# A change to a kernel

A Trainium2 kernel in raw Bass. Each change is traced through the code before it is run; then its result is given, and at the end why.

## The inputs

From the reference program:

~~~python
kernel_name = 'mk_seq_postln_d1_jaxref_r8_55fa6e'
~~~

The reference program's inputs, by name, type and shape:

~~~text
L0_attn_h_t: float32 [1, 2048, 128]
L0_attn_W_DQ: float32 [128, 32]
L0_attn_b_DQ: float32 [32]
L0_attn_W_UQ: float32 [32, 1024]
L0_attn_b_UQ: float32 [1024]
L0_attn_W_DKV: float32 [128, 32]
L0_attn_b_DKV: float32 [32]
L0_attn_W_UK: float32 [32, 1024]
L0_attn_b_UK: float32 [1024]
L0_attn_W_UV: float32 [32, 1024]
L0_attn_b_UV: float32 [1024]
L0_attn_W_QR: float32 [32, 256]
L0_attn_b_QR: float32 [256]
L0_attn_W_KR: float32 [128, 32]
L0_attn_b_KR: float32 [32]
L0_attn_W_O: float32 [1024, 128]
L0_attn_b_O: float32 [128]
L0_ffn_w_gate: int32 [384, 128]
L0_ffn_w_up: int32 [384, 128]
L0_ffn_w_down: int32 [128, 384]
~~~

## The kernel

This version passes the check below. Parts that the changes do not touch are left out, as marked.

~~~python
import numpy as np
import concourse.bass as bass
from concourse import mybir
from contextlib import ExitStack
F32 = mybir.dt.float32
F32R = mybir.dt.float32r
I32 = mybir.dt.int32
BF16 = mybir.dt.bfloat16
ALU = mybir.AluOpType
ACT = mybir.ActivationFunctionType
AX = mybir.AxisListType
def attention_ffn(nc, x, xT, latw, qw, wqr4, vw, bo, ffw, out, HEADS):
    P = 128
    S = x.shape[0]
    D = x.shape[1]
    R = wqr4.shape[2]
    FEAT = 2 * R
    QB = 512
    NJ = S // QB
    NB = HEADS * NJ
    QT = QB // P
    KT = S // P
    STEPS = KT // 2
    HALF = S // 2
    UNITS = 2 * QT
    AHEAD = UNITS + 3
    LO_AT = {3: 1, 5: 3, 7: 5, 0: 7}
    POOL_STEPS = (2, 4, 5)
    HI, SUM, LO, SUM2 = 0, R, 2 * R, 3 * R
    CR = SUM2 + 1
    DEN = D
    OC = D + 2
    H = ffw.shape[1] // 3
    HT = H // P
    SCALE = 1.0 / float(np.sqrt(P + R))
    WSCALE = float(np.float32(1.0 / 127.0))
    EPS = 1e-5
    assert UNITS == STEPS and D == P and x.shape[1] == P
    ctx = ExitStack()
    with ctx:
        def sb(name, shape, dt=F32):
            return ctx.enter_context(nc.sbuf_tensor(name, shape, dt))
        def ps(name, shape):
            return ctx.enter_context(nc.psum_tensor(name, shape, F32))
        def sem(name):
            return ctx.enter_context(nc.semaphore(name))
        xT_sb = sb("xT_sb", [P, S])
        resid = sb("resid", [P, KT, D])
        bo_sb = sb("bo_sb", [P, D])
# ... lines 50 to 58 left out
        wlat_sb, blat_sb = views(latw_sb, (2, 4 * R),
                                 (2,))
        qw_sb = sb("qw_sb", list(qw.shape))
        uq4_sb, ukb_sb, buq_sb, qbias = views(
            qw_sb, (HEADS, 4 * R),
            (HEADS, R + 1),
            (HEADS,),
            (HEADS,))
        vw_sb = sb("vw_sb", list(vw.shape))
        uv2_sb, wo_sb = views(vw_sb, (HEADS, CR),
# ... lines 69 to 76 stand in the diff
        mhalf = sb("mhalf", [P, KT])
        k_hi2 = sb("k_hi2", [P, S], F32R)
        k_lo2 = sb("k_lo2", [P, S], F32R)
        k_lo1 = sb("k_lo1", [FEAT + 2, S], F32R)
        cq_hl = sb("cq_hl", [P, S], F32R)
        vals = sb("vals", [P, KT, P], F32R)
        vals_b = sb("vals_b", [P, KT, FEAT], BF16)
        wqf = sb("wqf", [P, HEADS, FEAT])
        wq = sb("wq", [P, HEADS, FEAT], F32R)
        wq_now = sb("wq_now", [P, 2 * FEAT], F32R)
        qb_now = sb("qb_now", [P, 1])
        uwf = sb("uwf", [P, HEADS])
        uw = sb("uw", [P, HEADS], F32R)
        uconst = sb("uconst", [P, HEADS])
        u = sb("u", [P, HEADS * KT])
        ub = sb("ub", [P, HEADS])
        wvof = sb("wvof", [CR, HEADS, OC])
        wvo_hi = sb("wvo_hi", [CR, HEADS, OC], F32R)
        wvo_lo = sb("wvo_lo", [CR, HEADS, OC], F32R)
        q_hl = [sb(f"q_hl{j}", [P, QB], F32R) for j in range(NJ)]
        q_hm = [sb(f"q_hm{j}", [FEAT + 2, QB], F32R) for j in range(NJ)]
        mx_part = [sb(f"mx_part{j}", [P, QT, 4]) for j in range(2)]
        mx = sb("mx", [P, QT])
        mxu = sb("mxu", [P, QT])
        shift = sb("shift", [P, QT])
        shift_hl = sb("shift_hl", [P, QT, 2], F32R)
        NPH = 4
        p_hi = [sb(f"p_hi{n}", [P, 2 * QB], F32R) for n in range(NPH)]
# ... lines 105 to 112 stand in the diff
        ctx_ps = ps("ctx_ps", [P, QB])
        misc = ps("misc", [P, QB])
        outp = misc[:, :].rearrange("p (t c) -> p t c", t=2)
        stats = sb("stats", [P, KT, 6])
# ... lines 117 to 121 left out
        h_f = sb("h_f", [P, HT, QB])
        hidden_hi = (k_hi2, k_lo2)
        h_hi = [t[:, 0:HT * QB].rearrange("p (k q) -> p k q", k=HT) for t in hidden_hi]
        h_lo_sb = sb("h_lo_sb", [P, 2, HT, QB], F32R)
        h_lo = [h_lo_sb[:, n] for n in range(2)]
        sil = sb("sil", [P, HT, QB])
# ... lines 128 to 130 left out
        in_r = sem("in_r")
        in_v = sem("in_v")
        in_x = sem("in_x")
        in_f = sem("in_f")
        const = sem("const")
        ident_ok = sem("ident_ok")
        pool_r = sem("pool_r")
        pe_k = sem("pe_k")
        act_k = sem("act_k")
        dve_k = sem("dve_k")
        lo1_ok = sem("lo1_ok")
        pe_c = sem("pe_c")
# ... lines 143 to 145 left out
        act_w = sem("act_w")
        dve_w = sem("dve_w")
        u_ok = sem("u_ok")
        wvo_ok = sem("wvo_ok")
        wq_ok = sem("wq_ok")
# ... lines 151 to 154 left out
        unit_max = sem("unit_max")
# ... lines 156 to 161 left out
        pf_ok = sem("pf_ok")
        plo_dve = sem("plo_dve")
        plo_pool = sem("plo_pool")
# ... lines 165 to 170 stand in the diff
        added = sem("added")
        ffw_ok = sem("ffw_ok")
        ln = sem("ln")
        pool_ln = sem("pool_ln")
        x1T_ps = sem("x1T_ps")
        x1T_ok = sem("x1T_ok")
        x1lo_ok = sem("x1lo_ok")
        gate_ok = sem("gate_ok")
        up_ok = sem("up_ok")
        sil_ok = sem("sil_ok")
# ... lines 181 to 187 stand in the diff
        resid_v = x.rearrange("(t p) d -> p t d", p=P)
        out_v = out.rearrange("(t p) d -> p t d", p=P)
        def chunk(c):
            return slice(c * QB, (c + 1) * QB)
        def blocks(eng, body):
            body(0, 0)
            with eng.Fori(0, HEADS - 1) as t:
                for c in range(1, NJ + 1):
                    body(t, c)
            for c in range(NB - NJ + 1, NB):
                body(HEADS - 1, c - NB + NJ)
        def is_block(t, c):
            return not isinstance(t, int) or 0 <= NJ * t + c < NB
        def is_first(t, c):
            return isinstance(t, int) and NJ * t + c == 0
        def is_last(t):
            return isinstance(t, int) and t == HEADS - 1
        def nth(t, c):
            return t * NJ + c
# ... lines 207 to 210 left out
        def wait_lo(eng, t, c, s):
            c, s = c + s // STEPS, s % STEPS
            pool = len([k for k in POOL_STEPS if k <= s])
            n = len(POOL_STEPS)
            if s in POOL_STEPS:
                eng.wait_ge(plo_pool, t * (NJ * n) + (c * n + pool))
# ... lines 217 to 221 left out
        def first_use(t, c):
            return c == 1 and not isinstance(t, int)
        def step_index(t, c, s):
            return NJ * STEPS * t + c * STEPS + s if isinstance(t, int) else STEPS * NJ
        def head_of(t, c):
            return t + c // NJ
        def gate_t(k):
# ... lines 229 to 243 stand in the diff
        def _(sp):
            sp.dma_start(latw_sb[:, :], latw).then_inc(in_k, 16)
            for c in range(NJ):
                sp.dma_start(xT_sb[:, chunk(c)], xT[:, chunk(c)]).then_inc(in_t[c], 16)
                if c == 1:
                    sp.dma_start(qw_sb[:, :], qw).then_inc(in_q, 16)
                    sp.dma_start(wqf[:, :, R:FEAT], wqr4).then_inc(in_r, 16)
            sp.dma_start(resid[:, :, :], resid_v).then_inc(in_x, 16)
# ... lines 252 to 254 left out
            for j in range(NJ):
                sp.wait_ge(ln, (NJ + j + 1) * LN_ALL)
                sp.dma_start(out_v[:, j * QT:(j + 1) * QT, :], resid[:, j * QT:(j + 1) * QT, :]).then_inc(out_ok, 16)
            sp.wait_ge(out_ok, 16 * NJ)
        @block.gpsimd
        def _(pool):
            nc.gpsimd.memset(ones[:, :], 1.0).then_inc(const, 1)
            nc.gpsimd.memset(ident[:, :], 0.0).then_inc(const, 1)
            nc.gpsimd.memset(mhalf[:, :], -0.5).then_inc(const, 1)
            nc.gpsimd.memset(vals[:, :, SUM:LO].bitcast(F32), 0.0).then_inc(const, 1)
# ... lines 265 to 278 stand in the diff
                return t[:, :].rearrange("p (n c) -> p n c", n=2)
            pool.wait_ge(dve_w, DVE_W_ALL)
            nc.gpsimd.tensor_copy(twice(wq_now), wq[:, 0:1, :].to_broadcast([P, 2, FEAT])).then_inc(wq_ok, 1)
            pool.wait_ge(act_w, 5)
            pool.wait_ge(in_q, 16)
            nc.gpsimd.tensor_copy(qb_now[:, :], qbias[:, 0:1]).then_inc(wq_ok, 1)
            pool.wait_ge(in_x, 32)
            nc.gpsimd.tensor_tensor(resid[:, :, :], resid[:, :, :],
                                    bo_sb[:, :].unsqueeze(1).to_broadcast([P, KT, D]), ALU.add).then_inc(pool_r, 1)
# ... lines 288 to 290 left out
            nc.gpsimd.tensor_copy(wf_hi[:, :], wffn[:, :]).then_inc(ffw_ok, 1)
            pool.wait_ge(ffw_ok, 2)
            nc.gpsimd.tensor_tensor(wf_lo[:, :], wffn[:, :], wf_hi[:, :], ALU.subtract).then_inc(ffw_ok, 1)
            def rsqrt(n):
                cols = slice((n % NJ) * QT, (n % NJ + 1) * QT)
                pool.wait_ge(ln, n * LN_ALL + LN_VAR)
# ... lines 297 to 304 stand in the diff
                            wait_used(pool, t, c, s)
                        nc.gpsimd.tensor_tensor(p_lo[s % NPH][:, :], p_f[s % NPF][:, :], p_hi[s % NPH][:, :],
                                                ALU.subtract).then_inc(plo_pool, 1)
                    if s == STEPS - 2 and is_first(t, c):
                        pool.wait_ge(act_w, ACT_W_ALL)
                        nc.gpsimd.tensor_copy(wvo_hi[:, :, :], wvof[:, :, :]).then_inc(wvo_ok, 1)
                        pool.wait_ge(wvo_ok, 1)
                        nc.gpsimd.tensor_tensor(wvo_lo[:, :, :], wvof[:, :, :], wvo_hi[:, :, :],
                                                ALU.subtract).then_inc(wvo_ok, 1)
                    if s == STEPS - 2 and c == 1 and not isinstance(t, int):
                        pool.wait_ge(qlo_ok, t * NJ + NJ)
                        nc.gpsimd.tensor_copy(twice(wq_now),
                                              wq[:, bass.ds(t + 1, 1), :].to_broadcast([P, 2, FEAT])).then_inc(wq_ok, 1)
                        nc.gpsimd.tensor_copy(qb_now[:, :], qbias[:, bass.ds(t + 1, 1)]).then_inc(wq_ok, 1)
# ... lines 319 to 337 stand in the diff
                src = score[c // 2][:, (c % 2) * QB:(c % 2 + 1) * QB]
                nc.scalar.activation(k_hi2[:, chunk(c)], src, ACT.Identity, bias=blat_sb[:, 1:2]).then_inc(act_k, 1)
            def latent_queries(c):
                act.wait_ge(pe_c, c + 1)
                src = mscore[:, (c % 2) * QB:(c % 2 + 1) * QB]
                nc.scalar.activation(cq_hl[:, chunk(c)], src, ACT.Identity, bias=blat_sb[:, 0:1]).then_inc(act_c, 1)
            for c in range(NJ):
                if c < 2:
                    latent_queries(c)
                if c == 2:
                    act.wait_ge(pe_w, 1)
                    wqp = misc[:, 0:HEADS * (R + 1)].rearrange("p (h c) -> p h c", h=HEADS)
                    nc.scalar.copy(wqf[:, :, 0:R], wqp[:, :, 0:R]).then_inc(act_w, 1)
                    nc.scalar.copy(uwf[:, :], wqp[:, :, R]).then_inc(act_w, 1)
                    act.wait_ge(pe_w, 2)
                    act.wait_ge(in_q, 16)
                    for r in range(2):
                        nc.scalar.copy(qbias[FEAT * r:FEAT * r + R, :], ctx_ps[0:R, 0:HEADS]).then_inc(act_w, 1)
                    nc.scalar.copy(uconst[:, :], ctx_ps[:, HEADS:2 * HEADS]).then_inc(act_w, 1)
                keys(c)
            def queries(t, c):
                j = c % NJ
                act.wait_ge(proj_ok, nth(t, c) + 1)
                nc.scalar.activation(q_hl[j][:, :], misc[:, :], ACT.Identity, bias=qb_now[:, 0:1]).then_inc(qhi_ok, 1)
                nc.scalar.activation(q_hm[j][0:FEAT, :], misc[0:FEAT, :], ACT.Identity, bias=qb_now[0:FEAT, 0:1]).then_inc(qhi_ok, 1)
            def shift_row(t, c):
                act.wait_ge(row_ok, nth(t, c) + 1)
# ... lines 365 to 374 stand in the diff
                act.wait_ge(pe_w, 3 + n)
                vp = ctx_ps[:, :].rearrange("p (t c) -> p t c", t=KT // 2)
                kt = slice(n * KT // 2, (n + 1) * KT // 2)
                nc.scalar.copy(vals[:, kt, HI:HI + R], vp[:, :, 0:R]).then_inc(act_w, 1)
                nc.scalar.copy(vals[:, kt, LO:LO + R], vp[:, :, R:2 * R]).then_inc(act_w, 1)
                nc.scalar.copy(vals_b[:, kt, 0:R], vp[:, :, 0:R]).then_inc(act_w, 1)
            act.wait_ge(dve_k, NJ)
            for c in range(NJ):
                nc.scalar.copy(k_lo1[0:FEAT, chunk(c)], k_lo2[0:FEAT, chunk(c)]).then_inc(lo1_ok, 1)
            shift_row(0, 0)
            def output_weights(n):
                act.wait_ge(pe_w, 6 + n)
                nc.scalar.copy(wvof[:, n * HH:(n + 1) * HH, 0:D],
                               misc[0:CR, :].rearrange("p (h d) -> p h d", h=HH)).then_inc(act_w, 1)
            def body(t, c):
                for s in range(STEPS):
                    if s == 1 and not (isinstance(t, int) and NJ * t + c == 0):
                        context(t, c - 1)
                    act.wait_ge(score_ok, nstep(t, c, s) + 1)
                    if step_index(t, c, s) >= NPH:
                        act.wait_ge(pvhi_ok, nstep(t, c, s) - (NPH - 1))
# ... lines 396 to 401 stand in the diff
                        output_weights(s - 3)
                    if s == 6 and is_block(t, c + 1):
                        shift_row(t, c + 1)
                    if s == STEPS - 1 and is_last(t):
                        transposed(c - 1)
            def transposed(j):
                act.wait_ge(x1T_ps, j + 1)
# ... lines 409 to 429 stand in the diff
                dve.wait_ge(act_k, c + 1)
                src = score[c // 2][:, (c % 2) * QB:(c % 2 + 1) * QB]
                nc.vector.scalar_tensor_tensor(out=k_lo2[:, chunk(c)], in0=src, scalar=blat_sb[:, 1:2],
                                               in1=k_hi2[:, chunk(c)], op0=ALU.add, op1=ALU.subtract).then_inc(dve_k, 1)
            def latent_queries(c):
                dve.wait_ge(act_c, c + 1)
                src = mscore[:, (c % 2) * QB:(c % 2 + 1) * QB]
                nc.vector.scalar_tensor_tensor(out=cq_hl[lo, chunk(c)], in0=src[lo, :], scalar=blat_sb[lo, 0:1],
                                               in1=cq_hl[lo, chunk(c)], op0=ALU.add, op1=ALU.subtract).then_inc(dve_c, 1)
            dve.wait_ge(in_k, 16)
            for c in range(NJ):
                if c < 2:
                    latent_queries(c)
                if c == 1:
                    dve.wait_ge(in_q, 16)
                    nc.vector.tensor_tensor(ub[:, :], buq_sb[:, :], ukb_sb[:, :, R], ALU.mult).then_inc(u_ok, 1)
                if c == 2:
                    dve.wait_ge(act_w, 2)
# ... lines 448 to 451 left out
                    for r in (1, 3):
                        part = slice(R * r, R * (r + 1))
                        nc.vector.tensor_tensor(wq[part, :, :], wqf[part, :, :], wq[part, :, :], ALU.subtract).then_inc(dve_w, 1)
                        nc.vector.tensor_tensor(uw[part, :], uwf[part, :], uw[part, :], ALU.subtract).then_inc(dve_w, 1)
                keys(c)
            def queries(t, c):
                j = c % NJ
                dve.wait_ge(qhi_ok, nth(t, c) * 2 + 2)
                nc.vector.scalar_tensor_tensor(out=q_hl[j][lo, :], in0=misc[lo, :], scalar=qb_now[lo, 0:1], in1=q_hl[j][lo, :],
                                               op0=ALU.add, op1=ALU.subtract).then_inc(qlo_ok, 1)
            def unit(t, c, k, src=mscore):
                for i in range(2):
                    col = (k % 2) * 2 + i
                    dve.wait_ge(unit_ok, nhalf(t, c, k, i) + 1)
                    nc.vector.reduce_max(mx_part[(c + k // UNITS) % 2][:, k % UNITS // 2, col:col + 1],
                                         src[:, i * QB:(i + 1) * QB], AX.X).then_inc(unit_max, 1)
            def shifts(t, c):
                j, b = c % NJ, nth(t, c)
                off = head_of(t, c) * KT + j * QT
                uj = u[:, off:off + QT] if isinstance(off, int) else u[:, bass.ds(off, QT)]
                dve.wait_ge(unit_max, nhalf(t, c, UNITS, 0))
                nc.vector.reduce_max(mx[:, :], mx_part[c % 2][:, :, :], AX.X).then_inc(mchain, 1)
                dve.wait_ge(mchain, b * 4 + 1)
                nc.vector.tensor_tensor(mxu[:, :], mx[:, :], uj, ALU.add).then_inc(mchain, 1)
                dve.wait_ge(mchain, b * 4 + 2)
                nc.vector.tensor_tensor(shift[:, :], uj, mxu[:, :], ALU.subtract).then_inc(mchain, 1)
# ... lines 478 to 480 left out
                nc.vector.tensor_tensor(shift_hl[:, :, 1], shift[:, :], shift_hl[:, :, 0], ALU.subtract).then_inc(shift_ok, 1)
            def add_context(t, c, half):
                j, n = c % NJ, nth(t, c) * 2 + half
                dve.wait_ge(outp_ok, n + 1)
                rd = rden[:, 2 * half:2 * half + 2]
                nc.vector.reciprocal(rd, outp[:, :, DEN]).then_inc(den_ok, 1)
                dve.wait_ge(den_ok, n + 1)
                for i in range(2):
                    tile = j * QT + 2 * half + i
# ... lines 490 to 500 stand in the diff
                    dve.wait_ge(pe_w, 5)
                    nc.vector.tensor_tensor(u[:, :].rearrange("p (h t) -> p h t", h=HEADS),
                                            ctx_ps[:, 0:KT * HEADS].rearrange("p (t h) -> p h t", h=HEADS),
                                            uconst[:, :].unsqueeze(2).to_broadcast([P, HEADS, KT]), ALU.add).then_inc(u_ok, 1)
# ... lines 505 to 508 left out
            def body(t, c):
                for s in range(STEPS):
                    if s == 5 and is_block(t, c + 1):
                        shifts(t, c + 1)
                    k = s + AHEAD
                    if is_block(t, c + k // UNITS):
                        unit(t, c, k)
                    if s not in POOL_STEPS:
# ... lines 517 to 519 left out
                        nc.vector.tensor_tensor(p_lo[s % NPH][:, :], p_f[s % NPF][:, :], p_hi[s % NPH][:, :],
                                                ALU.subtract).then_inc(plo_dve, 1)
                    if s == 2 and is_block(t, c + 2):
                        queries(t, c + 2)
                    if s == 0 and not (isinstance(t, int) and NJ * t + c == 0):
                        context(t, c - 1)
                    if s in (3, 4) and not (isinstance(t, int) and NJ * t + c == 0):
                        add_context(t, c - 1, s - 3)
                    if s == STEPS - 1 and is_last(t):
                        transposed(c - 1)
                    if s == 5 and is_last(t):
                        dve.wait_ge(added, nth(t, c) * QT)
                        statistics(c - 1)
                    if s == 6 and is_last(t):
# ... lines 534 to 540 stand in the diff
            def statistics(n):
# ... lines 542 to 547 stand in the diff
            def normalise(n):
                j = n % NJ
                dve.wait_ge(pool_ln, 2 * n + 2)
# ... lines 551 to 588 stand in the diff
            pe.wait_ge(in_k, 16)
            for c in range(NJ):
                if c == 2:
                    pe.wait_ge(in_q, 16)
                    for h in range(HEADS):
                        last = nc.tensor.matmul(misc[:, h * (R + 1):(h + 1) * (R + 1)],
                                                uq4_sb[:, h, :], ukb_sb[:, h, :],
                                                start=True, stop=True)
                    last.then_inc(pe_w, 1)
                    for h in range(HEADS):
                        nc.tensor.matmul(ctx_ps[0:R, h:h + 1], ukb_sb[:, h, 0:R], buq_sb[:, h:h + 1], start=True, stop=True)
                    pe.wait_ge(u_ok, 1)
                    pe.wait_ge(const, CONST_ALL)
                    nc.tensor.matmul(ctx_ps[:, HEADS:2 * HEADS], ones[:, :], ub[:, :], start=True, stop=True).then_inc(pe_w, 1)
                pe.wait_ge(in_t[c], 16)
                if c < 2:
                    latent_queries(c)
                nc.tensor.matmul(score[c // 2][:, (c % 2) * QB:(c % 2 + 1) * QB], wlat_sb[:, 1, :], xT_sb[:, chunk(c)],
                                 start=True, stop=True).then_inc(pe_k, 1)
            pe.wait_ge(dve_c, 2)
            for c in range(2, NJ):
                latent_queries(c)
            def project(t, c):
                if c % NJ == 0:
                    pe.wait_ge(wq_ok, head_of(t, c) * 2 + 2)
# ... lines 614 to 621 left out
            def rows(t, c):
                pe.wait_ge(shift_ok, nth(t, c) + 1)
                for q in range(QT):
                    last = nc.tensor.matmul(misc[0:2, q * P:(q + 1) * P], shift_hl[:, q, :], ident_r[:, :],
                                            start=True, stop=True)
                last.then_inc(row_ok, 1)
            def scores(j, s):
                for a in range(2):
# ... lines 630 to 632 left out
                    last = nc.tensor.matmul(o, k_lo1[:, kt], q_hm[j][:, :], start=False, stop=True)
                last.then_inc(score_ok, 1)
            def contract(t, c, s):
                k = s % STEPS
                pe.wait_ge(phi_ok, nstep(t, c, s) + 1)
                for a in range(2):
                    last = nc.tensor.matmul(ctx_ps[:, :], vals[:, 2 * k + a, :], p_hi[k % NPH][:, a * QB:(a + 1) * QB],
                                            start=(k == 0 and a == 0), stop=False)
                last.then_inc(pvhi_ok, 1)
            def contract_lo(t, c, s):
# ... lines 643 to 645 left out
                for kk in (k - 1, k):
                    for a in range(2):
                        last = nc.tensor.matmul(ctx_ps[FEAT * a:FEAT * (a + 1), :], vals_b[:, 2 * kk + a, :],
                                                p_lo[kk % NPH][:, a * QB:(a + 1) * QB],
                                                start=False, stop=(kk == STEPS - 1))
                last.then_inc(pvlo_ok, 1)
            def project_context(t, c, half):
                hd = head_of(t, c)
                w_hi, w_lo = (w[:, hd, :] if isinstance(hd, int) else
                              w[:, bass.ds(hd, 1), :].rearrange("p a d -> p (a d)") for w in (wvo_hi, wvo_lo))
# ... lines 656 to 664 stand in the diff
                    o = (t % (KT // 2)) * 2 * R
                    nc.tensor.matmul(ctx_ps[:, o:o + R], k_hi2[0:R, t * P:(t + 1) * P], ident_r[0:R, 0:R],
                                     start=True, stop=True)
                    last = nc.tensor.matmul(ctx_ps[:, o + R:o + 2 * R], k_lo2[0:R, t * P:(t + 1) * P], ident_r[0:R, 0:R],
                                            start=True, stop=True)
                last.then_inc(pe_w, 1)
            def output_weights(n):
                for h in range(HH):
                    last = nc.tensor.matmul(misc[0:CR, h * D:(h + 1) * D], uv2_sb[:, n * HH + h, :],
                                            wo_sb[:, n * HH + h, :], start=True, stop=True)
# ... lines 675 to 680 stand in the diff
                if n == UNITS:
                    pe.wait_ge(qlo_ok, 2)
# ... lines 683 to 690 stand in the diff
                    values(0)
                if n == 2:
                    pe.wait_ge(dve_c, 2)
                    project(0, 1)
                if n == 3:
                    pe.wait_ge(act_w, 8)
                    values(1)
                if n == 5:
                    pe.wait_ge(dve_c, NJ)
                    pe.wait_ge(act_w, 11)
                    for t in range(KT):
# ... lines 702 to 711 stand in the diff
                first = isinstance(t, int) and NJ * t + c == 0
                for s in range(STEPS):
                    k = s + AHEAD
                    if s == 2 and is_block(t, c + 2):
                        pe.wait_ge(row_in, nth(t, c) + 1)
                        project(t, c + 2)
                    if s == 6 and is_block(t, c + 1):
                        if first:
                            pe.wait_ge(act_w, ACT_W_ALL)
                        else:
                            pe.wait_ge(added, nth(t, c) * QT)
                        rows(t, c + 1)
                    if is_block(t, c + k // UNITS):
                        if k % UNITS == 0:
                            pe.wait_ge(qlo_ok, nth(t, c + k // UNITS) + 1)
                        for i in range(2):
                            pe.wait_ge(unit_max, nhalf(t, c, k, i) - 1)
                            half_unit((c + k // UNITS) % NJ, k % UNITS, i)
                    nxt = c + (s + 1) // STEPS
# ... lines 731 to 742 stand in the diff
                            contract_lo(t, cc, LO_AT[s])
                    if s == 3 and first:
# ... lines 745 to 747 left out
                    if s == 4 and first:
                        pe.wait_ge(act_w, ACT_W_ALL - 1)
                        output_weights(1)
                    if s in (3, 4) and not first:
                        if s == 3:
                            pe.wait_ge(ctxlo_ok, nth(t, c))
                            if first_use(t, c):
                                pe.wait_ge(wvo_ok, 2)
                            if is_last(t) and c >= 2:
                                pe.wait_ge(x1lo_ok, c - 1)
                            elif is_block(t, c + 2):
                                pe.wait_ge(qlo_ok, nth(t, c + 2) + 1)
                            else:
                                pe.wait_ge(row_in, nth(t, c) + 1)
                        else:
                            pe.wait_ge(added, nth(t, c - 1) * QT + 2)
                        project_context(t, c - 1, s - 3)
                    if s == STEPS - 1 and is_last(t):
                        if is_block(t, c + 1):
                            pe.wait_ge(row_in, nth(t, c) + 2)
                        transpose(c - 1)
            def transpose(j):
                pe.wait_ge(ln, (j + 1) * LN_ALL)
                for q in range(QT):
                    last = nc.tensor.transpose(misc[:, q * P:(q + 1) * P], resid[:, j * QT + q, :], ident[:, :])
                last.then_inc(x1T_ps, 1)
# ... lines 774 to 789 stand in the diff
                        w = slice(off + k * P, off + (k + 1) * P)
                        nc.tensor.matmul(dst, wf_hi[:, w], x1_hi[:, chunk(j)], start=True, stop=False)
# ... lines 792 to 813 stand in the diff
def kernel(**inputs):
    import concourse.bacc as bacc
# ... lines 816 to 822 left out
    def cat(*parts):
        return np.concatenate(parts, axis=-1)
# ... lines 825 to 830 left out
    def load(*parts):
        return np.concatenate([p.reshape(p.shape[0], -1) for p in parts], axis=1)
# ... lines 833 to 855 left out
~~~

## The check

Each version is built for the chip and then run in the instruction-level simulator with its race detector on. The run must end, and the outputs must be finite and agree with the reference within bounds. A version can fail by a data race, a semaphore race, a deadlock, NaN or inf, wrong values, a read of memory that it has not written, or a refusal by the build. The simulator fills memory that was never written with NaN and refuses most reads of bytes that still belong to an earlier tile.

## Change 1, to the kernel above

~~~diff
--- before.py
+++ after.py
@@ -69,8 +69,8 @@
                               (HEADS, D))
         wint = sb("wint", [P, 2 * H + HT * D], I32)
         wffn = sb("wffn", [P, 2 * H + HT * D])
-        wf_hi = sb("wf_hi", [P, 2 * H + HT * D], F32R)
-        wf_lo = sb("wf_lo", [P, 2 * H + HT * D], F32R)
+        wf_hl = sb("wf_hl", [P, 2, 2 * H + HT * D], F32R)
+        wf_hi, wf_lo = wf_hl[:, 0], wf_hl[:, 1]
         ident = sb("ident", [P, P])
         ident_r = sb("ident_r", [P, P], F32R)
         ones = sb("ones", [P, P])
@@ -105,8 +105,9 @@
         p_lo = [sb(f"p_lo{n}", [P, 2 * QB], BF16) for n in range(NPH)]
         NPF = 4
         p_f = [sb(f"p_f{n}", [P, 2 * QB]) for n in range(NPF)]
-        ctx_hi = sb("ctx_hi", [CR, QB], F32R)
-        ctx_lo = sb("ctx_lo", [CR, QB], F32R)
+        ctx_low = sb("ctx_low", [R + 1, QB])
+        ctx_f = sb("ctx_f", [R + 1, QB])
+        ctx_hl = sb("ctx_hl", [CR, QB], F32R)
         rden = sb("rden", [P, QT])
         score = [ps(f"score{n}", [P, 2 * QB]) for n in range(2)]
         mscore = ps("mscore", [P, HALF])
@@ -165,6 +166,8 @@
         pvhi_ok = sem("pvhi_ok")
         pvlo_ok = sem("pvlo_ok")
         ctx_ok = sem("ctx_ok")
+        ctxsum_ok = sem("ctxsum_ok")
+        ctxhi_ok = sem("ctxhi_ok")
         ctxlo_ok = sem("ctxlo_ok")
         outp_ok = sem("outp_ok")
         den_ok = sem("den_ok")
@@ -181,7 +184,9 @@
         h_ok = sem("h_ok")
         hhi_ok = sem("hhi_ok")
         hlo_ok = sem("hlo_ok")
+        hlo_last = sem("hlo_last")
         down_ok = sem("down_ok")
+        y_hi = sem("y_hi")
         y_ok = sem("y_ok")
         out_ok = sem("out_ok")
         block = ctx.enter_context(nc.Block())
@@ -229,15 +234,22 @@
             return (score[0][:, 0:QB], score[0][:, QB:2 * QB], score[1][:, 0:QB])[k]
         def up_t(k):
             return (score[1][:, QB:2 * QB], mscore[:, 0:QB], mscore[:, QB:2 * QB])[k]
-        def down_t(j):
-            return ctx_ps[:, :]
-        EARLY = [score[0], score[1], mscore]
-        early = [EARLY[n % len(EARLY)] for n in range(AHEAD)]
+        def down_t(q):
+            return (ctx_ps, misc)[q // 2][:, (q % 2) * 2 * D:(q % 2 + 1) * 2 * D].rearrange("p (n d) -> p n d", n=2)
+        EARLY = (0, 1, 2, 0, 1, 2, 0, 1, 2, 1, 2)
+        early = [(score[0], score[1], mscore)[n] for n in EARLY]
+        def early_before(n):
+            return max([m for m in range(n) if EARLY[m] == EARLY[n]], default=None)
         WARM = 8
+        WARM_SPLIT = 10
+        NORM_AT = 1
+        CTX_HI_AT = 1
+        LAST_IN = (2, 1)
+        WARM_HIDDEN = 10
         HH = HEADS // 2
         DVE_W_ALL = 6
         ACT_W_ALL = 13
-        CONST_ALL = 12
+        CONST_ALL = 13
         LN_VAR = 2 * QT
         LN_ALL = LN_VAR + QT
         @block.sync
@@ -265,14 +277,15 @@
             nc.gpsimd.memset(vals[:, :, SUM2:P].bitcast(F32), 0.0).then_inc(const, 1)
             nc.gpsimd.memset(vals_b[:, :, SUM:FEAT], 0.0).then_inc(const, 1)
             nc.gpsimd.memset(wvof[:, :, D:OC], 0.0).then_inc(const, 1)
-            pool.wait_ge(const, 7)
+            nc.gpsimd.memset(ctx_hl[SUM:LO, :].bitcast(F32), 0.0).then_inc(const, 1)
+            pool.wait_ge(const, 8)
             nc.gpsimd.memset(vals[:, :, SUM:SUM + 1].bitcast(F32), 1.0).then_inc(const, 1)
             nc.gpsimd.memset(vals_b[:, :, SUM:SUM + 1], 1.0).then_inc(const, 1)
-            pool.wait_ge(const, 9)
+            pool.wait_ge(const, 10)
             nc.gpsimd.memset(wvof[SUM:SUM + 1, :, DEN:DEN + 1], 1.0).then_inc(const, 1)
-            pool.wait_ge(const, 10)
+            pool.wait_ge(const, 11)
             nc.gpsimd.memset(wvof[SUM2:CR, :, DEN:DEN + 1], 1.0).then_inc(const, 1)
-            pool.wait_ge(const, 11)
+            pool.wait_ge(const, 12)
             nc.gpsimd.affine_select(out=ident[:, :], in_=ident[:, :], compare_op=ALU.not_equal, fill=1.0,
                                     base=0, pattern=[[-1, P]], channel_multiplier=1).then_inc(const, 1)
             def twice(t):
@@ -297,8 +310,13 @@
                 nc.gpsimd.tensor_scalar(veps[:, cols], mv[:, cols, 1], EPS, None, ALU.add).then_inc(pool_ln, 1)
                 pool.wait_ge(pool_ln, 2 * n + 1)
                 nc.gpsimd.tensor_tensor(rstd[:, cols], veps[:, cols], mhalf[:, cols], ALU.pow).then_inc(pool_ln, 1)
+            def context_lo(t, c):
+                pool.wait_ge(ctxhi_ok, nth(t, c) + 1)
+                nc.gpsimd.tensor_tensor(ctx_hl[LO:CR, :], ctx_f[:, :], ctx_hl[0:R + 1, :], ALU.subtract).then_inc(ctxlo_ok, 1)
             def body(t, c):
                 for s in range(STEPS):
+                    if s == CTX_HI_AT + 1 and not is_first(t, c):
+                        context_lo(t, c - 1)
                     if s in POOL_STEPS:
                         pool.wait_ge(pf_ok, nstep(t, c, s) + 1)
                         if step_index(t, c, s) >= NPH:
@@ -319,19 +337,22 @@
                     if s == STEPS - 2 and is_last(t):
                         rsqrt(c - 1)
             blocks(pool, body)
-            rsqrt(NJ - 1)
+            context_lo(HEADS - 1, NJ - 1)
             for j in range(NJ):
                 for k in range(HT):
+                    if (j, k) == (NJ - 1, HT - 1):
+                        break
                     pool.wait_ge(hhi_ok, j * HT + k + 1)
                     if j >= 2:
-                        pool.wait_ge(down_ok, j - 1)
+                        pool.wait_ge(down_ok, 2 * (j - 1))
                     nc.gpsimd.tensor_tensor(h_lo[j % 2][:, k, :], h_f[:, k, :], h_hi[j % 2][:, k, :],
                                             ALU.subtract).then_inc(hlo_ok, 1)
-                if j >= 1:
-                    rsqrt(NJ + j - 1)
+                rsqrt(NJ + j - 1)
             rsqrt(2 * NJ - 1)
         @block.scalar
         def _(act):
+            act.wait_ge(const, CONST_ALL)
+            nc.scalar.activation(ident_r[:, :], ident[:, :], ACT.Identity).then_inc(ident_ok, 1)
             act.wait_ge(in_k, 16)
             def keys(c):
                 act.wait_ge(pe_k, c + 1)
@@ -365,10 +386,13 @@
                 nc.scalar.copy(q_hm[c % NJ][FEAT:FEAT + 2, :], misc[0:2, :]).then_inc(row_in, 1)
             def context(t, c):
                 act.wait_ge(pvlo_ok, t * (NJ * STEPS // 2) + (c + 1) * (STEPS // 2))
-                nc.scalar.copy(ctx_hi[:, :], ctx_ps[0:CR, :]).then_inc(ctx_ok, 1)
+                nc.scalar.copy(ctx_low[:, :], ctx_ps[LO:CR, :]).then_inc(ctx_ok, 1)
+            def context_hi(t, c):
+                act.wait_ge(ctxsum_ok, nth(t, c) + 1)
+                nc.scalar.copy(ctx_hl[0:R + 1, :], ctx_f[:, :]).then_inc(ctxhi_ok, 1)
+            latent_queries(2)
             queries(0, 0)
-            for c in range(2, NJ):
-                latent_queries(c)
+            latent_queries(3)
             for n in range(2):
                 if n == 1:
                     queries(0, 1)
@@ -396,6 +420,8 @@
                         wait_lo(act, t, c, s - NPH)
                     nc.scalar.activation(p_hi[s % NPH][:, :], score[s % 2][:, :], ACT.Exp, scale=SCALE).then_inc(phi_ok, 1)
                     nc.scalar.activation(p_f[s % NPF][:, :], score[s % 2][:, :], ACT.Exp, scale=SCALE).then_inc(pf_ok, 1)
+                    if s == CTX_HI_AT and not is_first(t, c):
+                        context_hi(t, c - 1)
                     if s == 2 and is_block(t, c + 2):
                         queries(t, c + 2)
                     if s in (3, 4) and is_first(t, c):
@@ -409,21 +435,21 @@
                 nc.scalar.copy(x1_hi[:, chunk(j)], misc[:, :]).then_inc(x1T_ok, 1)
             blocks(act, body)
             context(HEADS - 1, NJ - 1)
+            context_hi(HEADS - 1, NJ - 1)
             for j in range(NJ):
-                if j == 1:
-                    transposed(NJ - 1)
                 for k in range(HT):
+                    if (j, k) == LAST_IN:
+                        transposed(NJ - 1)
                     act.wait_ge(gate_ok, j * HT + k + 1)
                     nc.scalar.activation(sil[:, k, :], gate_t(k), ACT.Silu).then_inc(sil_ok, 1)
                 for k in range(HT):
                     act.wait_ge(h_ok, j * HT + k + 1)
                     if j >= 2:
-                        act.wait_ge(down_ok, j - 1)
+                        act.wait_ge(down_ok, 2 * (j - 1))
                     nc.scalar.copy(h_hi[j % 2][:, k, :], h_f[:, k, :]).then_inc(hhi_ok, 1)
         @block.vector
         def _(dve):
             dve.wait_ge(const, CONST_ALL)
-            nc.vector.tensor_copy(ident_r[:, :], ident[:, :]).then_inc(ident_ok, 1)
             nc.vector.memset(k_lo1[FEAT:FEAT + 2, :].bitcast(F32), 1.0).then_inc(ident_ok, 1)
             lo = slice(FEAT, 2 * FEAT)
             def keys(c):
@@ -490,11 +516,11 @@
                     nc.vector.scalar_tensor_tensor(out=resid[:, tile, :], in0=outp[:, i, 0:D],
                                                    scalar=rden[:, 2 * half + i:2 * half + i + 1], in1=resid[:, tile, :],
                                                    op0=ALU.mult, op1=ALU.add).then_inc(added, 1)
+            latent_queries(2)
             queries(0, 0)
+            latent_queries(3)
             for n in range(AHEAD):
                 unit(0, 0, n, early[n])
-                if n in (0, 1):
-                    latent_queries(n + 2)
                 if n == 4:
                     queries(0, 1)
                 if n == UNITS - 1:
@@ -534,7 +560,7 @@
                         normalise(c - 1)
             def context(t, c):
                 dve.wait_ge(ctx_ok, nth(t, c) + 1)
-                nc.vector.tensor_tensor(ctx_lo[:, :], ctx_ps[0:CR, :], ctx_hi[:, :], ALU.subtract).then_inc(ctxlo_ok, 1)
+                nc.vector.tensor_tensor(ctx_f[:, :], ctx_ps[0:R + 1, :], ctx_low[:, :], ALU.add).then_inc(ctxsum_ok, 1)
             def transposed(j):
                 dve.wait_ge(x1T_ok, j + 1)
                 nc.vector.tensor_tensor(x1_lo[:, chunk(j)], misc[:, :], x1_hi[:, chunk(j)], ALU.subtract).then_inc(x1lo_ok, 1)
@@ -542,6 +568,9 @@
                 j = n % NJ
                 for q in range(j * QT, (j + 1) * QT):
                     nc.vector.bn_stats(stats[:, q, :], resid[:, q, :]).then_inc(ln, 1)
+                variances(n)
+            def variances(n):
+                j = n % NJ
                 dve.wait_ge(ln, n * LN_ALL + QT)
                 for q in range(j * QT, (j + 1) * QT):
                     nc.vector.bn_aggr(mv[:, q, :], stats[:, q, :]).then_inc(ln, 1)
@@ -551,38 +580,56 @@
                 for q in range(j * QT, (j + 1) * QT):
                     nc.vector.tensor_scalar(resid[:, q, :], resid[:, q, :], mv[:, q, 0:1], rstd[:, q:q + 1],
                                             ALU.subtract, ALU.mult).then_inc(ln, 1)
-            def result(j):
-                tokens = resid[:, j * QT:(j + 1) * QT, :]
-                dve.wait_ge(down_ok, j + 1)
-                dve.wait_ge(ln, (j + 1) * LN_ALL)
-                nc.vector.tensor_tensor(tokens, down_t(j).rearrange("p (q d) -> p q d", q=QT), tokens, ALU.add).then_inc(y_ok, 1)
-                dve.wait_ge(y_ok, j + 1)
-                statistics(NJ + j)
-                normalise(NJ + j)
+            def result(j, parts):
+                for n in range(parts):
+                    dve.wait_ge(down_ok, 2 * j + 2 * (n + 1) // parts)
+                    dve.wait_ge(ln, (j + 1) * LN_ALL)
+                    for w in range(2):
+                        for half in range(n * 2 // parts, (n + 1) * 2 // parts):
+                            tokens = resid[:, j * QT + 2 * half:j * QT + 2 * half + 2, :]
+                            sums = (ctx_ps, misc)[half][:, :].rearrange("p (q n d) -> p q n d", q=2, n=2)[:, :, w, :]
+                            if w:
+                                dve.wait_ge(y_hi, 2 * j + half + 1)
+                            nc.vector.tensor_tensor(tokens, sums, tokens, ALU.add).then_inc(y_ok if w else y_hi, 1)
+                    dve.wait_ge(y_ok, 2 * j + 2 * (n + 1) // parts)
+                    for q in range(j * QT + n * QT // parts, j * QT + (n + 1) * QT // parts):
+                        nc.vector.bn_stats(stats[:, q, :], resid[:, q, :]).then_inc(ln, 1)
+                variances(NJ + j)
             blocks(dve, body)
             context(HEADS - 1, NJ - 1)
-            for half in range(2):
-                add_context(HEADS - 1, NJ - 1, half)
-            dve.wait_ge(added, NB * QT)
-            statistics(NJ - 1)
-            normalise(NJ - 1)
             for j in range(NJ):
-                if j == 1:
-                    transposed(NJ - 1)
                 for k in range(HT):
+                    if (j, k) == LAST_IN:
+                        transposed(NJ - 1)
                     dve.wait_ge(sil_ok, j * HT + k + 1)
                     dve.wait_ge(up_ok, j * HT + k + 1)
                     if j:
                         dve.wait_ge(hlo_ok, (j - 1) * HT + k + 1)
                     nc.vector.tensor_tensor(h_f[:, k, :], up_t(k), sil[:, k, :], ALU.mult).then_inc(h_ok, 1)
+                    if (j, k) == (NJ - 1, HT - 1):
+                        dve.wait_ge(hhi_ok, NJ * HT)
+                        dve.wait_ge(down_ok, 2 * (j - 1))
+                        nc.vector.tensor_tensor(h_lo[j % 2][:, k, :], h_f[:, k, :], h_hi[j % 2][:, k, :],
+                                                ALU.subtract).then_inc(hlo_last, 1)
+                    if k == NORM_AT and j:
+                        normalise(NJ + j - 2)
+                if j == 0:
+                    for half in range(2):
+                        add_context(HEADS - 1, NJ - 1, half)
+                    dve.wait_ge(added, NB * QT)
+                    statistics(NJ - 1)
                 if j:
-                    result(j - 1)
-            result(NJ - 1)
+                    result(j - 1, 1)
+            normalise(2 * NJ - 2)
+            result(NJ - 1, 2)
+            normalise(2 * NJ - 1)
         @block.tensor
         def _(pe):
+            def warm(dst, count):
+                for n in range(count):
+                    nc.tensor.matmul(dst[:, 0:P], ones[:, :], ones[:, :], start=True, stop=True)
             pe.wait_ge(const, 1)
-            for n in range(WARM):
-                nc.tensor.matmul(misc[:, 0:P], ones[:, :], ones[:, :], start=True, stop=True)
+            warm(misc, WARM)
             def latent_queries(c):
                 nc.tensor.matmul(mscore[:, (c % 2) * QB:(c % 2 + 1) * QB], wlat_sb[:, 0, :], xT_sb[:, chunk(c)],
                                  start=True, stop=True).then_inc(pe_c, 1)
@@ -656,9 +703,8 @@
                 for i in range(2):
                     q = slice((2 * half + i) * P, (2 * half + i + 1) * P)
                     o = outp[:, i, 0:OC]
-                    nc.tensor.matmul(o, ctx_hi[:, q], w_hi, start=True, stop=False)
-                    nc.tensor.matmul(o, ctx_hi[:, q], w_lo, start=False, stop=False)
-                    last = nc.tensor.matmul(o, ctx_lo[:, q], w_hi, start=False, stop=True)
+                    nc.tensor.matmul(o, ctx_hl[:, q], w_hi, start=True, stop=False)
+                    last = nc.tensor.matmul(o, ctx_hl[0:R + 1, q], w_lo[0:R + 1], start=False, stop=True)
                 last.then_inc(outp_ok, 1)
             def values(n):
                 for t in range(n * KT // 2, (n + 1) * KT // 2):
@@ -675,6 +721,8 @@
                 last.then_inc(pe_w, 1)
             pe.wait_ge(dve_c, 1)
             project(0, 0)
+            pe.wait_ge(act_w, 5)
+            warm(ctx_ps, WARM_SPLIT)
             pe.wait_ge(qlo_ok, 1)
             pe.wait_ge(dve_k, NJ)
             for n in range(AHEAD):
@@ -683,8 +731,8 @@
                 if early[n] is mscore:
                     pe.wait_ge(dve_c, NJ)
                 for i in range(2):
-                    if n >= len(EARLY):
-                        pe.wait_ge(unit_max, 2 * (n - len(EARLY)) + i + 1)
+                    if early_before(n) is not None:
+                        pe.wait_ge(unit_max, 2 * early_before(n) + i + 1)
                     half_unit(n // UNITS, n % UNITS, i, early[n])
                 if n == 0:
                     pe.wait_ge(act_w, 5)
@@ -702,10 +750,10 @@
                         last = nc.tensor.matmul(ctx_ps[:, t * HEADS:(t + 1) * HEADS], cq_hl[:, t * P:(t + 1) * P], uw[:, :],
                                                 start=True, stop=True)
                     last.then_inc(pe_w, 1)
-            rows(0, 0)
+                if n == AHEAD - 2:
+                    rows(0, 0)
             pe.wait_ge(row_in, 1)
             pe.wait_ge(lo1_ok, NJ)
-            pe.wait_ge(unit_max, 2 * AHEAD)
             scores(0, 0)
             pe.wait_ge(u_ok, 2)
             def body(t, c):
@@ -731,12 +779,14 @@
                     if is_block(t, nxt):
                         if s == STEPS - 1:
                             pe.wait_ge(row_in, nth(t, c + 1) + 1)
-                        if not (first and s == 0):
+                        if first and s == 0:
+                            pe.wait_ge(unit_max, 2 * AHEAD)
+                        else:
                             pe.wait_ge(pf_ok, nstep(t, c, s))
                         scores(nxt % NJ, (s + 1) % STEPS)
                     if not (first and s == 0):
                         if s == 1 and not first:
-                            pe.wait_ge(ctxlo_ok, nth(t, c))
+                            pe.wait_ge(ctxsum_ok, nth(t, c))
                         cc = c - 1 if s == 0 else c
                         contract(t, cc, (s - 1) % STEPS)
                         if s in LO_AT:
@@ -774,16 +824,14 @@
             blocks(pe, body)
             contract(HEADS - 1, NJ - 1, STEPS - 1)
             contract_lo(HEADS - 1, NJ - 1, STEPS - 1)
-            pe.wait_ge(x1lo_ok, NJ - 1)
-            pe.wait_ge(ctxlo_ok, NB)
-            project_context(HEADS - 1, NJ - 1, 0)
-            pe.wait_ge(added, (NB - 1) * QT + 2)
-            project_context(HEADS - 1, NJ - 1, 1)
             pe.wait_ge(ffw_ok, 3)
             pe.wait_ge(pf_ok, NB * STEPS)
             def gate_up(j):
                 pe.wait_ge(x1lo_ok, j + 1)
                 for k in range(HT):
+                    if (j, k) == LAST_IN:
+                        pe.wait_ge(y_ok, 2)
+                        transpose(NJ - 1)
                     if j:
                         pe.wait_ge(h_ok, (j - 1) * HT + k + 1)
                     for off, dst, done in ((0, gate_t(k), gate_ok), (H, up_t(k), up_ok)):
@@ -792,22 +840,37 @@
                         nc.tensor.matmul(dst, wf_lo[:, w], x1_hi[:, chunk(j)], start=False, stop=False)
                         nc.tensor.matmul(dst, wf_hi[:, w], x1_lo[:, chunk(j)], start=False, stop=True).then_inc(done, 1)
             def down(j):
-                pe.wait_ge(hlo_ok, j * HT + HT)
-                if j:
-                    pe.wait_ge(y_ok, j)
+                if j == NJ - 1:
+                    pe.wait_ge(h_ok, j * HT + 1)
+                    warm(score[0], WARM_HIDDEN)
+                pe.wait_ge(hlo_ok, j * HT + HT - (j == NJ - 1))
+                if j == NJ - 1:
+                    pe.wait_ge(hlo_last, 1)
+                if j == 0:
+                    pe.wait_ge(added, NB * QT)
+                else:
+                    pe.wait_ge(y_ok, 2 * j)
+                    pe.wait_ge(x1lo_ok, NJ)
                 for q in range(QT):
                     tok = slice(q * P, (q + 1) * P)
-                    o = down_t(j)[:, q * D:(q + 1) * D]
+                    o = down_t(q)
                     for k in range(HT):
                         w = slice(2 * H + k * D, 2 * H + (k + 1) * D)
-                        nc.tensor.matmul(o, h_hi[j % 2][:, k, tok], wf_hi[:, w], start=(k == 0), stop=False)
-                        nc.tensor.matmul(o, h_hi[j % 2][:, k, tok], wf_lo[:, w], start=False, stop=False)
-                        last = nc.tensor.matmul(o, h_lo[j % 2][:, k, tok], wf_hi[:, w], start=False, stop=(k == HT - 1))
-                last.then_inc(down_ok, 1)
+                        if k < HT - 1:
+                            nc.tensor.matmul(o, h_hi[j % 2][:, k, tok], wf_hl[:, :, w], start=(k == 0), stop=False)
+                        last = nc.tensor.matmul(o[:, 0, :], h_lo[j % 2][:, k, tok], wf_hi[:, w], start=False, stop=False)
+                        if k == HT - 1:
+                            last = nc.tensor.matmul(o, h_hi[j % 2][:, k, tok], wf_hl[:, :, w], start=False, stop=True)
+                    if q % 2 == 1:
+                        last.then_inc(down_ok, 1)
             for j in range(NJ):
-                if j == 1:
-                    transpose(NJ - 1)
                 gate_up(j)
+                if j == 0:
+                    pe.wait_ge(x1lo_ok, NJ - 1)
+                    pe.wait_ge(ctxlo_ok, NB)
+                    project_context(HEADS - 1, NJ - 1, 0)
+                    pe.wait_ge(added, (NB - 1) * QT + 2)
+                    project_context(HEADS - 1, NJ - 1, 1)
                 if j:
                     down(j - 1)
             down(NJ - 1)
~~~

### Trace

1. Hunks in order.
- `wf_hl` replaces `wf_hi`/`wf_lo`, which become views of it.
- `ctx_low`, `ctx_f` [R+1, QB] and `ctx_hl` [CR, QB] replace `ctx_hi`/`ctx_lo`.
- New semaphores: `ctxsum_ok`, `ctxhi_ok`, `hlo_last`, `y_hi`.
- `down_t(q)` spans `ctx_ps` and `misc`; new `EARLY`; `CONST_ALL` = 13.
- Pool: memset of `ctx_hl[SUM:LO]`, `context_lo`, `rsqrt` moved.
- ACT: `ident_r` copy, `context`, `context_hi`, prologue order, `LAST_IN`.
- DVE: prologue order, `context`, `result`, tail order.
- PE: `warm`, `project_context`, `rows(0, 0)` moved, `down` rewritten.

2. Sizes. `lo = slice(FEAT, 2*FEAT)` and `wq_now` [P, 2*FEAT] give FEAT=64, R=32, CR=97. Eight PSUM banks give HALF=1024, so S=2048, NJ=4, QT=4, STEPS=8, AHEAD=11. `gate_t` has three entries, so HT=3. SBUF: three QB tiles replace two, 2 KiB more; the total cannot be formed.

3. `const`. Eight memsets, wait 8, two more, wait 10, 11, 12, `affine_select` makes 13. ACT's `ident_r` copy follows `act.wait_ge(const, CONST_ALL)`. `ident_ok` now rises from two engines; no printed line waits on it.

4. Context chain, block b=0. ACT waits `pvlo_ok` ≥ 4 and copies `ctx_ps[64:97]` to `ctx_low`; DVE waits `ctx_ok` ≥ 1 and adds `ctx_ps[0:33]`; ACT waits `ctxsum_ok` ≥ 1; Pool waits `ctxhi_ok` ≥ 1; PE waits `ctxlo_ok` ≥ 1 at s=3.
Is `ctx_ps` restarted too early? `contract(k=0)` at s=1 follows `pe.wait_ge(ctxsum_ok, nth(t, c))`, the last reader.
Cycle? ACT's `context_hi` follows its Exp of step 1, whose scores PE issued at s=0. DVE's `context` sits at s=0 behind `unit`, `p_lo` and `ctx_ok`, all available. The chain advances.

5. Who writes `ctx_hl`? The memset covers rows 32..63, ACT rows 0..32, Pool rows 64..96. The memset precedes ACT's write through `const` ≥ 13. All 97 rows are written before the first matmul.
Overwrite for the next block: `ctxsum_ok` depends on `pvlo_ok`, which PE raises after the earlier `project_context` matmuls; the Trainium skill (TensorE: Matmul & The Clock Gate) states that matmuls complete in program order. `ctx_f` is rewritten after that `pvlo_ok`, which follows PE's `ctxlo_ok` wait.
Operands: DVE has one PSUM input. Pool's two SBUF inputs start at partition 0, its output at 64; whether the build accepts that shift on GpSimd the Trainium skill does not say.
Values: row 32 of `ctx_ps` holds the `p_hi` sum and the a=0 sum from `contract_lo`; row 96 gets the a=1 sum from `contract_lo`, since `vals[:, :, SUM2:P]` is zero. Their sum is the full denominator; `wvof` has DEN ones at rows 32 and 96. The construction of `uv2_sb` is left out.

6. Prologue on `mscore`. PE issues `latent_queries(2)` and `(3)` after `dve_c` ≥ 2. ACT runs lq(2), queries(0,0), lq(3); DVE does the same. `project(0,0)` needs `wq_ok`, from `dve_w`, raised earlier. n=2 writes `mscore` behind `pe.wait_ge(dve_c, NJ)`. No cycle forms.
`warm(ctx_ps)` follows `act_w` ≥ 5, after ACT's fifth copy reads `ctx_ps`; `values(0)` comes after it on PE.

7. Early units. EARLY predecessors: n=9 → 7, wait 15,16; n=10 → 8, wait 17,18. `rows(0,0)` after n=9 needs `shifts(0,0)`, which needs `unit_max` ≥ 16; the DVE lines 505 to 508 placing it are left out. `scores(0,0)` writes `score[0]`, last read by unit 6 (counts 13,14), covered by waits 15 to 18. `score[1]` was read by unit 9; `unit_max` ≥ 22 precedes `scores(0,1)`.

8. Tail on PE, j=0. `gate_up(0)` waits `x1lo_ok` ≥ 1, `pf_ok`. `up_t(1)`, `up_t(2)` write `mscore`, read by units in earlier blocks, none in the last; PE waited `row_in` derived from them. `project_context` writes `misc` after `x1lo_ok` ≥ 3. DVE's `transposed(2)` ran at s=7, so it is met. DVE does h_f k=0..2, then `add_context`; PE's half 1 waits `added` ≥ (NB-1)·4+2, reached after half 0.

9. `ln` count, LN_ALL=12, each n: 4 stats, 4 aggr, 4 normalise. After the body: 36. j=0: statistics(3) → 44. j=1,k=1: normalise(3) → 48; result(0) → 56. j=2: normalise(4) → 60; result(1) → 68. j=3: normalise(5) → 72; result(2) → 80; normalise(6) → 84; result(3), normalise(7) → 96. The order matches `n * LN_ALL`. Pool: rsqrt(3) after j=0, rsqrt(4) after j=1 waiting 56. DVE's h_f(2,k) needs `hlo_ok` 4..6, issued before rsqrt(4). rsqrt(5) waits 68, before hlo(3,0), which needs h_f(3,0), after result(1). `pool_ln` counts stay 2n+2.

10. `down(0)` waits `hlo_ok` ≥ 3 and `added` ≥ NB·4, the last reader of `misc`; `ctx_ps` was released through `ctxlo_ok` ≥ NB. At (2,1) PE waits `y_ok` ≥ 2 (result(0) read `misc`), then `transpose(3)` waits `ln` ≥ 48. ACT: sil(2,0), `transposed(3)`; DVE: h_f(2,0), `transposed(3)`. `down(1)` waits `x1lo_ok` ≥ 4 before rewriting `misc`. PE's `h_ok` ≥ 4 for (2,0) is met by DVE at j=1.

11. `sil[:, k]` rewrite: ACT waits `gate_ok`, PE waited `h_ok` of the previous j. `h_f` rewrite: `hlo_ok` ≥ (j-1)·3+k+1, at most 9; Pool reaches 11. `h_lo[1][:, 2]` on DVE: `hhi_ok` ≥ 12 and `down_ok` ≥ 4 order it. `warm(score[0])` follows `h_ok` ≥ 10, writing bank `gate_t(0)` whose Silu preceded h_f(3,0).

12. Accumulation in `down`. q=0 uses columns 0..255, q=1 columns 256..511 of one bank. Per the Trainium skill (PSUM — Partial Sum Buffer), q=1's `start=True` clears bits, not data, and q=0 is finished. The k=0 matmul writes all 256 columns first; later ones add. `down_ok` rises after q=1 and q=3, two per j, matching `2 * (j - 1)`.

13. `result`. parts=1: `down_ok` ≥ 2j+2; `y_hi` 2j+1, 2j+2 order the second adds; `y_ok` ≥ 2j+2 precedes stats. parts=2, j=3: n=0 waits `down_ok` 7, reads `ctx_ps` while PE writes `misc`, another bank; `y_hi` 7, `y_ok` 7; n=1 waits 8. `variances(7)` waits 84+4=88. `stats` and `mv` rewrites follow `ln` ≥ (j+1)·12 and the rsqrt-gated normalise. In result(3) the stats columns 12..15 were read by variances(3), below `ln` 48.

14. Weighing. No printed line leaves a race, cycle or unwritten read. The riskiest new access is `transpose(NJ - 1)` into `misc` between two `down` groups, closed by `pe.wait_ge(y_ok, 2)` before and `pe.wait_ge(x1lo_ok, NJ)` after. Remaining risk lies in the placement of `shifts(0, 0)`, float32r handling and the Pool partition shift. A pass is expected.

Verdict before the run: it passes the check (chance of passing: 66 in 100).

### Result

The version failed with a data race.

~~~text
RaceCondition: Serialization hazard (Pool instruction with Q7 core 2 writing SBUF partitions 32-47 then Pool instruction with Q7 core 0 writing SBUF partitions 32-47): the earlier instruction is Pool instruction #11 and engine Pool is only synchronized with Pool instructions through #4 when the current instruction issues; two Q7 cores both reading, or both writing, the same 16 SBUF partitions at the same time can corrupt data and hang the Pool engine (seen on trn2 hardware). Make the Pool engine wait for the earlier instruction's completion before it issues the current one.
Earlier instruction:
I-80 :  PL Memset out=[dt.float32@wvof_set+128:[[1040, 97], [130, 8], [1, 2]]] mode=Const constant=0  update:S[const]++1
Current instruction:
I-81 :  PL Memset out=[dt.float32@ctx_hl_set+16384:[[512, 32], [1, 512]]] mode=Const constant=0  update:S[const]++1
~~~

## Trying a fix

I-80 is `memset(wvof[:, :, D:OC])` on 97 partitions, so Q7 core 2 writes 32-47. I-81 is the added `memset(ctx_hl[SUM:LO])`: it starts at 32, so core 0 writes 32-47. `wait_ge(const, 7)` became 8 and moved behind it, leaving Pool synchronised only through #4, not #11. A wait for 7 belongs between them. `context_lo` repeats the slip: its output starts at 64, so cores 0 to 2 write 64-96, while ordinary Pool instructions use cores 4 to 6 there. Step 2's `p_lo` follows it unwaited; `wvo_lo` and the loop's `qb_now` can precede it unwaited, as its `ctxhi_ok` chain covers neither. Waits on `ctxlo_ok`, `wvo_ok` and `wq_ok` close these. The last head's `rsqrt` is covered through DVE's `normalise`; earlier `p_lo` likely through PE.

~~~diff
--- before.py
+++ after.py
@@ -278,4 +278,5 @@
             nc.gpsimd.memset(vals_b[:, :, SUM:FEAT], 0.0).then_inc(const, 1)
             nc.gpsimd.memset(wvof[:, :, D:OC], 0.0).then_inc(const, 1)
+            pool.wait_ge(const, 7)
             nc.gpsimd.memset(ctx_hl[SUM:LO, :].bitcast(F32), 0.0).then_inc(const, 1)
             pool.wait_ge(const, 8)
@@ -314,4 +315,5 @@
                 pool.wait_ge(ctxhi_ok, nth(t, c) + 1)
                 nc.gpsimd.tensor_tensor(ctx_hl[LO:CR, :], ctx_f[:, :], ctx_hl[0:R + 1, :], ALU.subtract).then_inc(ctxlo_ok, 1)
+                pool.wait_ge(ctxlo_ok, nth(t, c) + 1)
             def body(t, c):
                 for s in range(STEPS):
@@ -330,4 +332,5 @@
                         nc.gpsimd.tensor_tensor(wvo_lo[:, :, :], wvof[:, :, :], wvo_hi[:, :, :],
                                                 ALU.subtract).then_inc(wvo_ok, 1)
+                        pool.wait_ge(wvo_ok, 2)
                     if s == STEPS - 2 and c == 1 and not isinstance(t, int):
                         pool.wait_ge(qlo_ok, t * NJ + NJ)
@@ -335,4 +338,5 @@
                                               wq[:, bass.ds(t + 1, 1), :].to_broadcast([P, 2, FEAT])).then_inc(wq_ok, 1)
                         nc.gpsimd.tensor_copy(qb_now[:, :], qbias[:, bass.ds(t + 1, 1)]).then_inc(wq_ok, 1)
+                        pool.wait_ge(wq_ok, t * 2 + 4)
                     if s == STEPS - 2 and is_last(t):
                         rsqrt(c - 1)
~~~

Every added wait names a count that Pool itself has already issued: `const` 7, `ctxlo_ok` nth+1, `wvo_ok` 2, and `wq_ok` 2 from the prologue plus 2 per loop pass, so none can deadlock. No space or increment total changes. What remains is a second fault that the early stop hid: the placement of `shifts(0, 0)`, or the chain covering earlier `p_lo` writes. A pass is more likely than not. Chance of passing: 71 in 100.

The patched version passed the check.

The pass confirms that the waits remove the fault; the patched version was not run on a chip. The memset and the shifted subtract stay on Pool, so this is a cure. It gives up the overlap of those Pool instructions between cores, and `wvo_lo` is awaited earlier than `context_lo` needs. The waits on `ctxlo_ok`, `wvo_ok` and `wq_ok` were not tested alone, and the cover of earlier `p_lo` writes through PE rests on left-out lines.

## Why change 1 failed

The deciding rule comes from the message: two Q7 cores must not both write, or both read, the same 16 partitions at once, even in different tensors. The Trainium skill (GPSIMD Engine Reference) agrees that consecutive Pool instructions are no barrier between cores. Before the change, the seven unfenced memsets all start at partition 0, and those on `wvof[SUM:SUM + 1]` and `wvof[SUM2:CR]` sit between `const` waits.

On trn2 such a meeting has been seen to corrupt data and hang the engine; whether the cores meet depends on timing.

The trace in hindsight. Step 3 visited the place but only counted: "Eight memsets, wait 8, two more, wait 10, 11, 12". The counts are right. It never compared the new memset with its Pool neighbour. Step 5 ordered it only against another engine: "The memset precedes ACT's write through `const` ≥ 13". Neither asked whether back-to-back Pool writes to different tensors need a wait.

The printed code showed the difference: the existing offset memsets on `wvof` each have a `pool.wait_ge(const, ...)` directly before and after, though each writes other bytes than the Pool instructions next to it.

Step 5 treated the Pool output at partition 64 as a question of build acceptance. The build accepted it and the patched version keeps the line; the risk there was ordering between cores. Step 14's "No printed line leaves a race" is false.

To carry over. When a GpSimd compute instruction is added or moved, count its cores from each operand's start partition. Where it and another Pool instruction both write, or both read, the same 16 partitions with different cores, the later one must be ordered after the earlier one's completion, by a direct wait, a chain of waits or an explicit drain, even when the tensors differ. Check both the Pool instructions before it and those after it.
